# A change to a kernel

A Trainium2 kernel in raw Bass. Each change is traced through the code before it is run; then its result is given, and at the end why.

## The inputs

From the reference program:

~~~python
kernel_name = 'mk_vit_tower_d1_tok_img768_r4_f00210'
~~~

The reference program's inputs, by name, type and shape:

~~~text
x: float32 [16, 3, 64, 64]
L0_tok_W0: float32 [64, 48]
L0_tok_b0: float32 [64]
L0_tok_W1: float32 [64, 192]
L0_tok_b1: float32 [64]
L0_tok_W2: float32 [64, 768]
L0_tok_b2: float32 [64]
L0_tok_Wf: float32 [192, 192]
L0_tok_bf: float32 [192]
L0_tok_idx0: int32 [4096]
L0_tok_idx1: int32 [1024]
L0_tok_idx2: int32 [256]
L0_attn_W_attn: float32 [192, 576]
L0_attn_b_attn: float32 [576]
L0_attn_W_proj: float32 [192, 192]
L0_attn_b_proj: float32 [192]
L0_ffn_weights_in: float32 [21, 192]
L0_ffn_weights_out: float32 [21, 192]
~~~

## The kernel

This version passes the check below. Parts that the changes do not touch are left out, as marked.

~~~python
import concourse.bass as bass
from concourse import mybir
from contextlib import ExitStack
B, CH, IMG = 16, 3, 64
GP, EMB = 16, 64
D = 3 * EMB
S = IMG * IMG // GP
P = 128
TT = S // P
NT = B * TT
H, HS = 12, 16
HALF = D // 2
# ... lines 13 to 22 left out
PARTS = 3
KQ = 6 * HS
KM = KQ + 2
# ... lines 26 to 32 stand in the diff
class Image:
    def __init__(self, pair, off):
        self.pair, self.off = pair, off
        number = off if isinstance(pair, int) else None
        self.first, self.second, self.late, self.last = number == 0, number == 1, number == B - 2, number == B - 1
    def __add__(self, n):
        return Image(self.pair, self.off + n)
    def __sub__(self, n):
        return Image(self.pair, self.off - n)
    def count(self, per, more=0):
        return self.pair * (2 * per) + (self.off * per + more)
def vit_tower_kernel(nc, x0, x1, x2, ix0, ix1, ix2, w0, w1t, w2t, wft, bcol, bf,
# ... lines 45 to 51 left out
    with ctx:
        def sb(name, shape, dt=fp32):
            return ctx.enter_context(nc.sbuf_tensor(name, shape, dt))
        def sem(name):
            return ctx.enter_context(nc.semaphore(name))
# ... lines 57 to 90 left out
        PART = [sb(f"PART{i}", [HALF, 4, S], bf16) for i in range(PARTS)]
        RES = sb("RES", [HALF, 4, S])
        QS = [sb(f"QS{i}", [KM, H, S], bf16) for i in range(RING)]
        KS = [sb(f"KS{i}", [KM, H, S], bf16) for i in range(RING)]
# ... lines 95 to 97 left out
        MT = sb("MT", [2 * HG, G, S], bf16)
# ... lines 99 to 121 left out
        PT = sb("PT", [P, SU, 512])
# ... lines 123 to 137 left out
        ld_first = sem("ld_first")
        g2r_ok = sem("g2r_ok")
        ht_ps, ht_ok = sem("ht_ps"), sem("ht_ok")
        ld_idx, ld_const, ld_interp, ld_z2 = sem("ld_idx"), sem("ld_const"), sem("ld_interp"), sem("ld_z2")
        g2_in, g1_in = sem("g2_in"), sem("g1_in")
        g1r_ok, g0r_ok = sem("g1r_ok"), sem("g0r_ok")
        g0_in = [sem(f"g0_in{t}") for t in range(TT)]
        pe_a, pe_d = sem("pe_a"), sem("pe_d")
        act_a, dve_d = sem("act_a"), sem("dve_d")
        va_init = sem("va_init")
        stat, var_ok, sd_ok, rstd_ok, nmr_ok = sem("stat"), sem("var_ok"), sem("sd_ok"), sem("rstd_ok"), sem("nmr_ok")
        xn_ok, xt_ps, xnt_ok, qk_ps, p0_ok, r_ok, p1_ok, p2_ok = [
            sem(n) for n in ("xn_ok", "xt_ps", "xnt_ok", "qk_ps", "p0_ok", "r_ok", "p1_ok", "p2_ok")]
        stacked = [sem(f"stacked_{w}") for w in "qk"]
        v_ps, v_ok = sem("v_ps"), sem("v_ok")
        s_ps, max_ok, mh_ok, mp_ok, mt_ps, mt_ok = [
            sem(n) for n in ("s_ps", "max_ok", "mh_ok", "mp_ok", "mt_ps", "mt_ok")]
        st_ps, exp_ok, av_ps, ot_ok, m_in, cut_ok, carried = [sem(n) for n in ("st_ps", "exp_ok", "av_ps", "ot_ok", "m_in", "cut_ok", "carried")]
        t1_ps, rc_ok, on_ok, t2_ps, ont_ok, pj_ps, h2_ok = [
            sem(n) for n in ("t1_ps", "rc_ok", "on_ok", "t2_ps", "ont_ok", "pj_ps", "h2_ok")]
        w6_ok, x2p_ok, lgt_ok, lt_ps, ch_ok, cr_ok, cm_ok, c6_ok = [
            sem(n) for n in ("w6_ok", "x2p_ok", "lgt_ok", "lt_ps", "ch_ok", "cr_ok", "cm_ok", "c6_ok")]
        st2_ok, mv2_ok = sem("st2_ok"), sem("mv2_ok")
        ld_ones = sem("ld_ones")
        bpv_ps, bpv_ok, hb_ok = sem("bpv_ps"), sem("bpv_ok"), sem("hb_ok")
        x2_ok, x2t_ps, x2t_ok, lg_ps, lg_ok, ge_ok, tree = [
            sem(n) for n in ("x2_ok", "x2t_ps", "x2t_ok", "lg_ps", "lg_ok", "ge_ok", "tree")]
        co_ok, cot_ps, cot_ok, o_ps, o_ok = [
            sem(n) for n in ("co_ok", "cot_ps", "cot_ok", "o_ps", "o_ok")]
        out_ok = sem("out_ok")
# ... lines 168 to 180 left out
        def _(sp):
            for t, src in ((I2, ix2), (I1, ix1), (I0, ix0)):
                sp.dma_start(t[:, :], src).then_inc(ld_idx, 16)
            sp.dma_start(ID[:, :], identf).then_inc(ld_first, 16)
            for h in range(2):
                sp.dma_start(W2S[h * F2:(h + 1) * F2, :, :],
                             w2t[h * GP // 2 * F2:(h + 1) * GP // 2 * F2, :].rearrange("(g f) e -> f g e", g=GP // 2)).then_inc(ld_first, 16)
            sp.dma_start(W1S[:, :, :], w1t.rearrange("(g f) e -> f g e", g=2)).then_inc(ld_first, 16)
            sp.dma_start(WFS[:, :, :], wft.rearrange("(l e) o -> e l o", l=3)).then_inc(ld_first, 16)
            sp.dma_start(W0S[:, :], w0).then_inc(ld_first, 16)
            sp.dma_start(BC[:, :], bcol).then_inc(ld_first, 16)
            for t, src in ((BFB, bf), (BP, bp)):
                sp.dma_start(t[:, :], src.rearrange("(a n) -> a n", a=1).broadcast_to([P, D])).then_inc(ld_const, 16)
            sp.dma_start(LH[GP * F0:P, :, :].rearrange("k (b t) n -> k b (t n)", b=B),
                         interp.rearrange("k (a n) -> k a n", a=1).broadcast_to([T2 + T1, B, S])).then_inc(ld_interp, 16)
            sp.dma_start(BVC[:, :], bvc).then_inc(ld_const, 16)
            sp.dma_start(BQK[:, :], bqk).then_inc(ld_const, 16)
            sp.dma_start(WQ[:, 0, :], wa[0:P, 0:2 * D]).then_inc(ld_const, 16)
            sp.dma_start(WQ[REST:P, 1, :], wa[P:D, 0:2 * D]).then_inc(ld_const, 16)
            for t, src, c in ((WV, wa, 2 * D), (WP, wp, 0)):
                sp.dma_start(t[:, 0, :], src[REST:D, c:c + D]).then_inc(ld_const, 16)
                sp.dma_start(t[0:REST, 1, :], src[0:REST, c:c + D]).then_inc(ld_const, 16)
            sp.dma_start(WIN[:, :, :], wint.rearrange("(k p) n -> p k n", k=2)).then_inc(ld_const, 16)
            sp.dma_start(WEX, wext).then_inc(ld_const, 16)
            sp.dma_start(SEL[:, :], sel).then_inc(ld_const, 16)
            sp.dma_start(IDB[:, :], identb).then_inc(ld_const, 16)
            sp.dma_start(MASKQ[:, :, :], maskq.rearrange("q (a k) -> q a k", a=1).broadcast_to([P, 4, P])).then_inc(ld_const, 16)
            for i in range(RING):
                sp.dma_start(KS[i][KQ:KM, :, :].rearrange("r h s -> r (h s)"), onesk).then_inc(ld_ones, 16)
            sp.wait_ge(act_a, 6)
# ... lines 211 to 247 stand in the diff
                             HT[:, QD * k:QD * (k + 1), :]).then_inc(out_ok, 16)
            sp.wait_ge(out_ok, 16 * NQ)
        @block.gpsimd
        def _(pool):
# ... lines 252 to 260 left out
            for i in range(VRING):
                pool.memset(VA[i][:, :, :, HS:32], 0.0).then_inc(va_init, 1)
            pool.wait_ge(va_init, VRING)
            for i in range(VRING):
                pool.memset(VA[i][:, :, :, HS:HS + 1], 1.0).then_inc(va_init, 1)
            pool.memset(CARRY[:, :], 0.0).then_inc(va_init, 1)
            pool.wait_ge(va_init, 2 * VRING + 1)
            def low(b, w):
                pool.wait_ge(p1_ok, b.count(2, w + 1))
                pool.tensor_tensor(PART[2][:, 2 * w:2 * w + 2, :], RES[:, 2 * w:2 * w + 2, :], PART[1][:, 2 * w:2 * w + 2, :],
                                   ALU.subtract).then_inc(p2_ok, 1)
            def biased(b):
                pool.wait_ge(xn_ok, b.count(1, 1))
                if b.first:
                    pool.wait_ge(bpv_ok, 1)
                hv = HT[:, TT * b.off:TT * (b.off + 1), :]
                pool.tensor_tensor(hv, hv, BPV[:, :].rearrange("p (a d) -> p a d", a=1).broadcast_to([P, TT, D]), ALU.add).then_inc(hb_ok, 1)
            def causal(b, g, own):
                n = 2 * g + own
                if not (b.first and n == 0):
                    pool.wait_ge(carried, b.count(6, n))
                pool.wait_ge(exp_ok, b.count(SU, 3 * g + 2 + own))
                pool.tensor_tensor(CARRY[:, 1:2], CARRY[:, 0:1], CARRY[:, 0:1], ALU.add).then_inc(carried, 1)
                for r in ([0, 1], [2])[own]:
                    n = 2 if r < 2 else 4
# ... lines 286 to 313 stand in the diff
                pool.wait_ge(nmr_ok, 4 if k < NQ - 1 else 5)
                if k >= XQ:
                    pool.wait_ge(x2t_ps, k - XQ + 1)
# ... lines 317 to 324 left out
        def _(act):
# ... lines 326 to 359 left out
            def front(b):
                act.wait_ge(xt_ps, b.count(1, 1))
                nc.scalar.copy(XNT[:, :, :], BANK[MB][:, :].rearrange("p (k s) -> p k s", k=2)).then_inc(xnt_ok, 1)
            def norm(b):
                act.wait_ge(nmr_ok, 2 if b.off < 2 else 3)
                if not b.first:
                    act.wait_ge(xt_ps, b.count(1))
                for t in range(TT):
                    k = TT * b.off + t
                    ins = nc.scalar.activation(XN[:, t, :], HT[:, k, :], ACT.Identity, bias=NMR[:, k:k + 1], scale=RSTD[:, k:k + 1])
                ins.then_inc(xn_ok, 1)
            def values(b):
                act.wait_ge(v_ps, b.count(1, 1))
                if b.first:
                    act.wait_ge(va_init, 2 * VRING)
                if b.off >= VRING:
                    act.wait_ge(av_ps, (b - VRING + 1).count(3))
                nc.scalar.copy(VA[b.off % VRING][:, :, :, 0:HS], BANK[MA][:, 0:2 * D].rearrange("p (t h d) -> p t h d", t=TT, h=H)).then_inc(v_ok, 1)
            def first_part(b, w):
                act.wait_ge(qk_ps, b.count(2, w + 1))
                if not b.first:
                    act.wait_ge(stacked[w], b.count(6 * 16))
                for m in range(2):
                    ins = nc.scalar.activation(PART[0][:, 2 * w + m, :], BANK[MB][0:HALF, m * S:(m + 1) * S],
                                               ACT.Identity, bias=BQK[:, 2 * w + m:2 * w + m + 1])
                ins.then_inc(p0_ok, 1)
            def middle(b, w):
                act.wait_ge(r_ok, b.count(2, w + 1))
                nc.scalar.copy(PART[1][:, 2 * w:2 * w + 2, :], RES[:, 2 * w:2 * w + 2, :]).then_inc(p1_ok, 1)
            def outputs_t(b):
                act.wait_ge(t2_ps, b.count(1, 1))
                nc.scalar.copy(ONT[:, :, :], BANK[MA][:, :].rearrange("p (k s) -> p k s", k=2)).then_inc(ont_ok, 1)
            def out_group(b, late):
                if not b.first and not late:
                    act.wait_ge(t1_ps, b.count(2))
                if late:
                    act.wait_ge(av_ps, b.count(3, 3))
                    nc.scalar.copy(OT[:, 2, :], BANK[O_BANK[1]][:, 0:S]).then_inc(ot_ok, 1)
                else:
                    act.wait_ge(av_ps, b.count(3, 2))
                    nc.scalar.copy(OT[:, 0:2, :], BANK[O_BANK[0]][:, :].rearrange("p (g s) -> p g s", g=2)).then_inc(ot_ok, 1)
            def exp(b, par, v):
                act.wait_ge(st_ps, b.count(SU, v + 1))
                if not b.first and v % 3 == 0:
                    act.wait_ge(av_ps, (b - 1).count(3, v // 3 + 1))
                nc.scalar.activation(PT[:, v, :], BANK[T_BANK[(SU * par + v) % 2]][:, :], ACT.Exp, scale=SCALE).then_inc(exp_ok, 1)
            def maxima(b, g):
# ... lines 407 to 441 stand in the diff
            for t in range(TT):
                patches_t(t, 0)
                patches_t(t, 1)
# ... lines 445 to 456 left out
            norm(Image(0, 0))
            front(Image(0, 0))
            tokens(1, 4)
            act.wait_ge(ld_const, 16 * N_CONST)
            first_part(Image(0, 0), 0)
            tokens(1, 5)
            tokens(1, 6)
            middle(Image(0, 0), 0)
            first_part(Image(0, 0), 1)
            tokens(1, 7)
            middle(Image(0, 0), 1)
            norm(Image(0, 1))
# ... lines 469 to 480 stand in the diff
            def tokens_t(k):
                act.wait_ge(x2t_ps, k + 1)
                if k >= 2:
# ... lines 484 to 508 left out
            exp(last, 1, 6)
# ... lines 510 to 539 left out
        def _(dve):
# ... lines 541 to 591 left out
            def row_max(b, par, u):
                dve.wait_ge(s_ps, b.count(SU, u + 1))
                if u % 3 == 0 and not b.first:
                    dve.wait_ge(mp_ok, (b - 1).count(G, u // 3 + 1))
                bank = BANK[S_BANK[(SU * par + u) % 2]]
                g, r = u // 3, u % 3
                if r == 0:
                    nc.vector.reduce_max(MX[:, 0, HG * g:HG * (g + 1)], bank[:, :].rearrange("p (h k) -> p h k", h=4), AX.X).then_inc(max_ok, 1)
                else:
                    nc.vector.reduce_max(MX[:, 1, HG * g + 2 * r - 2:HG * g + 2 * r], bank[:, :].rearrange("p (h k) -> p h k", h=2), AX.X).then_inc(max_ok, 1)
            def rest(b, w):
                dve.wait_ge(p0_ok, b.count(2, w + 1))
                if not b.first:
                    dve.wait_ge(p2_ok, (b - 1).count(2, w + 1))
                for m in range(2):
                    ins = nc.vector.scalar_tensor_tensor(RES[:, 2 * w + m, :], BANK[MB][0:HALF, m * S:(m + 1) * S],
                                                         BQK[:, 2 * w + m:2 * w + m + 1], PART[0][:, 2 * w + m, :], ALU.add, ALU.subtract)
                ins.then_inc(r_ok, 1)
            def normalise(b, t):
                dve.wait_ge(t1_ps, b.count(2, t + 1))
                o = BANK[T1_BANK[t]][:, 0:3 * P].rearrange("p (h c) -> p h c", h=H)
                nc.vector.reciprocal(RC[:, t, :], o[:, :, HS]).then_inc(rc_ok, 1)
                dve.wait_ge(rc_ok, b.count(2, t + 1))
                nc.vector.tensor_tensor(ON[:, t, :].rearrange("p (h c) -> p h c", h=H), o[:, :, 0:HS],
                                        RC[:, t, :].rearrange("p (h a) -> p h a", a=1).broadcast_to([P, H, HS]), ALU.mult).then_inc(on_ok, 1)
            def minus_max(b, g):
                dve.wait_ge(max_ok, b.count(SU, 3 * g + 3))
                if not b.first:
                    dve.wait_ge(mt_ps, (b - 1).count(G, g + 1))
                mx = MX[:, :, HG * g:HG * (g + 1)]
                nc.vector.tensor_scalar(MP[:, g, :, 0, :], mx, -1.0, None, ALU.mult).then_inc(mh_ok, 1)
                dve.wait_ge(mh_ok, b.count(G, g + 1))
                nc.vector.scalar_tensor_tensor(MP[:, g, :, 1, :], mx, -1.0, MP[:, g, :, 0, :], ALU.mult, ALU.subtract).then_inc(mp_ok, 1)
            def residual(b):
                dve.wait_ge(pj_ps, b.count(1, 1))
                dve.wait_ge(hb_ok, b.count(1, 1))
                hv = HT[:, TT * b.off:TT * (b.off + 1), :]
                nc.vector.tensor_tensor(hv, BANK[MA][:, 0:2 * D].rearrange("p (t d) -> p t d", t=2), hv, ALU.add).then_inc(h2_ok, 1)
            def residual_statistics(b):
                dve.wait_ge(h2_ok, b.count(1, 1))
                for t in range(TT):
                    nc.vector.bn_stats(ST2[:, t, :], HT[:, TT * b.off + t, :]).then_inc(st2_ok, 1)
# ... lines 634 to 646 stand in the diff
                minus_max(b, 1)
# ... lines 648 to 659 stand in the diff
                    residual_statistics(b - 2)
            patches(0)
            for q in range(B // 2):
# ... lines 663 to 672 left out
            rest(Image(0, 0), 0)
            statistics(1, 5)
            statistics(1, 6)
            rest(Image(0, 0), 1)
# ... lines 677 to 688 left out
            nc.vector.tensor_tensor(WPART[:, 2, :], WR, WPART[:, 1, :], ALU.subtract).then_inc(w6_ok, 1)
            dve.wait_ge(w6_ok, 4)
            nc.vector.tensor_scalar(W6[:, :], WPART[:, 0, :], SEL[:, 0:1], None, ALU.mult).then_inc(w6_ok, 1)
# ... lines 692 to 703 stand in the diff
            rstd(4, slice(0, lim))
            def norm2(k):
                dve.wait_ge(nmr_ok, 4 if k < NQ - 1 else 5)
# ... lines 707 to 782 left out
        def _(pe):
# ... lines 784 to 862 left out
                ins.then_inc(ht_ps, 1)
            def xn_t(b):
# ... lines 865 to 880 stand in the diff
                for m in range(2):
                    nc.tensor.matmul(BANK[MB][0:HALF, m * S:(m + 1) * S], WQ[:, 0, (2 * w + m) * HALF:(2 * w + m + 1) * HALF],
# ... lines 883 to 886 left out
            def values_wait(b):
                pe.wait_ge(xnt_ok, b.count(1, 1))
                if b.first:
                    pe.wait_ge(ht_ok, B)
                elif b.second:
# ... lines 892 to 899 stand in the diff
            def values_narrow(b, t):
                return nc.tensor.matmul(BANK[MA][:, t * D:(t + 1) * D], XNT[0:REST, 0, t * P:(t + 1) * P], WV[0:REST, 1, :],
                                        start=False, stop=True, skip_group_check=True)
            def project_wait(b):
                pe.wait_ge(ont_ok, b.count(1, 1))
                if b.off + 2 < B:
                    pe.wait_ge(mt_ok, G * (b.off + 2) + 1)
# ... lines 907 to 912 left out
            def queries_and_values(b):
                qk_wait(b, 0)
                qk_wide(b, 0)
                values_wait(b)
                values_wide(b)
                for x in range(2):
                    q = qk_narrow(b, 0, x)
                    v = values_narrow(b, x)
                q.then_inc(qk_ps, 1)
                v.then_inc(v_ps, 1)
            def keys_and_project_wide(b, old):
# ... lines 924 to 926 left out
                if old is not None:
                    project_wait(old)
                    project_wide(old)
            def keys_and_project_narrow(b, old):
                for x in range(2):
                    if b is not None:
                        q = qk_narrow(b, 1, x)
                    if old is not None:
                        p = project_narrow(old, x)
                if b is not None:
                    q.then_inc(qk_ps, 1)
                if old is not None:
                    p.then_inc(pj_ps, 1)
            def keys_and_project(b, old):
                keys_and_project_wide(b, old)
                keys_and_project_narrow(b, old)
            def scores(b, par, u):
                n = SU * par + u
                if b.first:
                    if u >= 2:
                        pe.wait_ge(max_ok, u - 1)
                else:
                    pe.wait_ge(max_ok, b.count(SU, u - 1))
                bank = BANK[S_BANK[n % 2]]
                g, r = u // 3, u % 3
                if r == 0:
                    for j in range(HG):
                        h = HG * g + j
                        nc.tensor.matmul(bank[:, j * P:(j + 1) * P], QS[b.off % RING][0:KQ, h, 0:P], KS[b.off % RING][0:KQ, h, 0:P], start=j == 0, stop=False)
                    nc.tensor.matmul(bank[:, :], IDB[:, :], MASKQ[:, :, :].rearrange("p a k -> p (a k)"), start=False, stop=True).then_inc(s_ps, 1)
                else:
                    for j in range(2):
                        h = HG * g + 2 * (r - 1) + j
# ... lines 960 to 981 stand in the diff
                ins.then_inc(mt_ps, 1)
            def scores_t(b, par, v):
                if b.first:
                    if v >= 2:
                        pe.wait_ge(exp_ok, v - 1)
                else:
                    pe.wait_ge(exp_ok, b.count(SU, v - 1))
                bank = BANK[T_BANK[(SU * par + v) % 2]]
                g, r = v // 3, v % 3
                if r == 0:
                    pe.wait_ge(m_in, b.count(G * 16, 16 * (g + 1)))
                if r < 2:
                    for j in range(2):
                        h = HG * g + 2 * r + j
                        ins = nc.tensor.matmul(bank[:, j * S:(j + 1) * S], KS[b.off % RING][:, h, 0:P], QS[b.off % RING][:, h, :], start=j == 0, stop=j == 1)
                else:
                    for j in range(HG):
                        h = HG * g + j
                        ins = nc.tensor.matmul(bank[:, j * P:(j + 1) * P], KS[b.off % RING][:, h, P:S], QS[b.off % RING][:, h, P:S], start=j == 0, stop=j == HG - 1)
                ins.then_inc(st_ps, 1)
            def weighted(b, par, g):
                pe.wait_ge(cut_ok, b.count(SU, 3 * g + 3))
                if g == 0 and not b.first:
                    pe.wait_ge(ot_ok, (b - 1).count(2, 1))
                if g == 2 and not b.first:
                    pe.wait_ge(on_ok, b.count(2))
                if g == 0:
                    pe.wait_ge(v_ok, b.count(1, 1))
                bank = BANK[O_BANK[g // 2]]
                c = (g % 2) * S
                for j in range(4):
                    nc.tensor.matmul(bank[32 * j:32 * j + 32, c:c + S], VA[b.off % VRING][:, 0, 4 * g + j, :],
                                     PT[:, 3 * g + j // 2, (j % 2) * S:(j % 2 + 1) * S], start=True, stop=False, skip_group_check=True)
                for j in range(4):
                    ins = nc.tensor.matmul(bank[32 * j:32 * j + 32, c + P:c + S], VA[b.off % VRING][:, 1, 4 * g + j, :],
                                           PT[:, 3 * g + 2, j * P:(j + 1) * P], start=False, stop=True, skip_group_check=True)
                ins.then_inc(av_ps, 1)
            def out_t(b, t):
                pe.wait_ge(ot_ok, b.count(2, 2))
                if t == 1:
                    pass
                elif b.first:
                    pe.wait_ge(mt_ok, b.count(G, G + 1))
                else:
                    pe.wait_ge(h2_ok, b.count(1))
                for g in range(3):
                    ins = nc.tensor.transpose(BANK[T1_BANK[t]][:, g * P:(g + 1) * P], OT[:, g, t * P:(t + 1) * P], ID[:, :])
                ins.then_inc(t1_ps, 1)
            def on_t(b):
                pe.wait_ge(on_ok, b.count(2, 2))
                for k in range(2):
                    for t in range(TT):
# ... lines 1034 to 1080 stand in the diff
                patches_t(t, 0)
                patches_t(t, 1)
                tokens(t, 0)
# ... lines 1084 to 1091 left out
            xn_t(Image(0, 0))
# ... lines 1093 to 1100 left out
            keys_and_project(Image(0, 0), None)
# ... lines 1102 to 1106 left out
            pe.wait_ge(r_ok, 2)
            nc.tensor.matmul(BANK[7][:, 0:D], BVC[:, 0:1].broadcast_to([P, P]), WP[:, 0, :], start=True, stop=False)
            nc.tensor.matmul(BANK[7][:, 0:D], BVC[0:REST, 1:2].broadcast_to([REST, P]), WP[0:REST, 1, :], start=False, stop=True).then_inc(bpv_ps, 1)
            pe.wait_ge(bpv_ok, 1)
            xn_t(Image(0, 1))
# ... lines 1112 to 1123 stand in the diff
                if k >= 2:
                    pe.wait_ge(x2p_ok, k - 1)
                if k == 0:
                    pe.wait_ge(max_ok, SU * B)
                elif k == 2:
                    pe.wait_ge(exp_ok, SU * B)
# ... lines 1130 to 1136 left out
            def logits(k):
                pe.wait_ge(x2t_ok, 2 * (k + 1))
                if k == 0:
                    pe.wait_ge(mt_ok, G * B)
# ... lines 1141 to 1147 left out
            def logits_back(k):
                pe.wait_ge(lgt_ok, k + 1)
                u = k // (NQ // 2)
                if k % (NQ // 2) == 0:
                    if u == 0:
                        pe.wait_ge(ot_ok, 2 * B - 1)
# ... lines 1154 to 1206 left out
            pe.wait_ge(w6_ok, 4 + PARTS)
# ... lines 1208 to 1235 left out
        by = a.reshape(a.shape[:-1] + (2, H // 2, 2, HS))
# ... lines 1237 to 1270 left out
~~~

## The check

Each version is built for the chip and then run in the instruction-level simulator with its race detector on. The run must end, and the outputs must be finite and agree with the reference within bounds. A version can fail by a data race, a semaphore race, a deadlock, NaN or inf, wrong values, a read of memory that it has not written, or a refusal by the build. The simulator fills memory that was never written with NaN and refuses most reads of bytes that still belong to an earlier tile. The race detector takes semaphore waits and drains, with what follows from them, as order. Queue order serves between TensorE's matmuls and transposes, except in the row-tile case below; on another engine it does not order a compute instruction's write after an earlier compute instruction's read, whatever the distance. It also counts as data races, when nothing orders them, two engines on one PSUM bank and 32-partition quadrant, reads included; two matmuls from different row tiles of one tiling mode into one bank and quadrant; and two Pool instructions in which different Q7 cores both read or both write the same 16 partitions, the cores being counted from each operand's start partition. A wait on an engine's compute instruction covers its earlier compute instructions. Most reads of SBUF or PSUM bytes last written under another tensor's name are refused, padding included.

## Change 1, to the kernel above

~~~diff
--- before.py
+++ after.py
@@ -26,7 +26,7 @@
 G = 3
 HG = H // G
 SU = 9
-VRING, RING = 3, 3
+VRING, RING = 4, 3
 REST = D - P
 SCALE = 0.25
 TERMS = (((0, 1, 2), (3, 4), (5,)), ((0, 3, 5), (1, 4), (2,)))
@@ -211,37 +211,45 @@
             for b in range(B):
                 r = (b % 8) * T2
                 sp.dma_start(RH[GP * F0:GP * F0 + T2, b, :], Z2[r:r + T2, b // 8, :]).then_inc(ld_z2, 16)
-            def step(b, par, has_front, has_own=True):
-                f = b + 1
-                def stack(w, n, dst):
-                    if has_front:
-                        sp.wait_ge((p0_ok, p1_ok, p2_ok)[n], f.count(2, w + 1))
-                        for k in TERMS[w][n]:
-                            sp.dma_start(dst[HS * k:HS * (k + 1), :, :].rearrange("r h s -> r (h s)"),
-                                         PART[n][:, 2 * w:2 * w + 2, :].rearrange("p m s -> p (m s)")).then_inc(stacked[w], 16)
-                def maxima(g):
-                    if has_own:
-                        sp.wait_ge(mt_ok, b.count(G, g + 1))
-                        sp.dma_start(QS[b.off % RING][KQ:KM, HG * g:HG * (g + 1), :],
-                                     MT[:, g, :]).then_inc(m_in, 16)
-                if has_front and b.off >= RING - 1:
-                    sp.wait_ge(st_ps, SU * (b.off - RING + 2))
-                stack(0, 0, QS[f.off % RING])
-                stack(0, 1, QS[f.off % RING])
-                maxima(0)
-                stack(0, 2, QS[f.off % RING])
-                stack(1, 0, KS[f.off % RING])
-                stack(1, 1, KS[f.off % RING])
-                maxima(1)
-                stack(1, 2, KS[f.off % RING])
-                maxima(2)
-            step(Image(0, -1), 1, True, False)
-            step(Image(0, 0), 0, True)
-            step(Image(0, 1), 1, True)
-            for n in range(2, B - 2):
-                step(Image(0, n), n % 2, True)
-            step(Image(0, B - 2), 0, True)
-            step(Image(0, B - 1), 1, False)
+            def stack(f, w, n):
+                sp.wait_ge((p0_ok, p1_ok, p2_ok)[n], f.count(2, w + 1))
+                dst = (QS, KS)[w][f.off % RING]
+                for k in TERMS[w][n]:
+                    sp.dma_start(dst[HS * k:HS * (k + 1), :, :].rearrange("r h s -> r (h s)"),
+                                 PART[n][:, 2 * w:2 * w + 2, :].rearrange("p m s -> p (m s)")).then_inc(stacked[w], 16)
+            def maxima(b, g):
+                sp.wait_ge(mt_ok, b.count(G, g + 1))
+                sp.dma_start(QS[b.off % RING][KQ:KM, HG * g:HG * (g + 1), :], MT[:, g, :]).then_inc(m_in, 16)
+            for w in range(2):
+                for part in range(PARTS):
+                    stack(Image(0, 0), w, part)
+            for w in range(2):
+                for part in range(PARTS):
+                    stack(Image(0, 1), w, part)
+                    if (w, part) == (0, 1):
+                        maxima(Image(0, 0), 0)
+            maxima(Image(0, 0), 1)
+            stack(Image(0, 2), 0, 0)
+            stack(Image(0, 2), 0, 1)
+            stack(Image(0, 2), 0, 2)
+            maxima(Image(0, 0), 2)
+            for part in range(PARTS):
+                stack(Image(0, 2), 1, part)
+            for n in range(1, B):
+                b, f = Image(0, n), Image(0, n + 2)
+                if n + 2 < B:
+                    sp.wait_ge(st_ps, SU * n)
+                    stack(f, 0, 0)
+                maxima(b, 0)
+                if n + 2 < B:
+                    stack(f, 0, 1)
+                    stack(f, 0, 2)
+                    stack(f, 1, 0)
+                maxima(b, 1)
+                if n + 2 < B:
+                    stack(f, 1, 1)
+                    stack(f, 1, 2)
+                maxima(b, 2)
             for k in range(NQ):
                 sp.wait_ge(o_ok, 2 * k + 2)
                 sp.dma_start(out[QD * k * P:QD * (k + 1) * P, :].rearrange("(t p) d -> p t d", p=P),
@@ -286,28 +294,26 @@
                     e = PT[:, 3 * g + r, :].rearrange("p (h q) -> p h q", h=n)[:, :, 0:P]
                     pool.affine_select(out=e, in_=e, compare_op=ALU.is_ge, fill=0.0, base=0,
                                        pattern=[[0, n], [1, P]], channel_multiplier=-1).then_inc(cut_ok, 1)
-            def step(b, has_front, has_back):
-                if has_back:
+            def step(b):
+                f = b + 2
+                if not b.first:
                     causal(b - 1, 2, 0)
-                if has_front:
-                    low(b + 1, 0)
-                if has_back:
+                if f.off < B:
+                    low(f, 0)
+                if not b.first:
                     causal(b - 1, 2, 1)
-                if has_front:
-                    low(b + 1, 1)
                 causal(b, 0, 0)
                 causal(b, 0, 1)
                 biased(b)
+                if f.off < B:
+                    low(f, 1)
                 causal(b, 1, 0)
                 causal(b, 1, 1)
-            low(Image(0, 0), 0)
-            low(Image(0, 0), 1)
-            step(Image(0, 0), True, False)
-            step(Image(0, 1), True, True)
-            for n in range(2, B - 2):
-                step(Image(0, n), True, True)
-            step(Image(0, B - 2), True, True)
-            step(Image(0, B - 1), False, True)
+            for n in range(2):
+                low(Image(0, n), 0)
+                low(Image(0, n), 1)
+            for n in range(B):
+                step(Image(0, n))
             causal(Image(0, B - 1), 2, 0)
             causal(Image(0, B - 1), 2, 1)
             for k in range(2, NQ):
@@ -407,35 +413,58 @@
                 act.wait_ge(mt_ps, b.count(G, g + 1))
                 bank = MA if g == 0 else MB
                 nc.scalar.copy(MT[:, g, :], BANK[bank][0:2 * HG, 0:S // 2].bitcast(bf16)).then_inc(mt_ok, 1)
-            def step(b, par, has_ahead, has_front, has_back, has_old):
+            def first_step():
+                b = Image(0, 0)
+                first_part(b + 1, 0)
+                values(b + 1)
+                maxima(b, 0)
+                middle(b + 1, 0)
+                norm(b + 2)
+                first_part(b + 1, 1)
+                middle(b + 1, 1)
+                maxima(b, 1)
+                front(b + 2)
+                exp(b, 0, 0)
+                norm(b + 3)
+                exp(b, 0, 1)
+                exp(b, 0, 2)
+                first_part(b + 2, 0)
+                values(b + 2)
+                exp(b, 0, 3)
+                middle(b + 2, 0)
+                exp(b, 0, 4)
+                first_part(b + 2, 1)
+                exp(b, 0, 5)
+                middle(b + 2, 1)
+                front(b + 3)
+                maxima(b, 2)
+            def step(b, par):
+                f = b + 2
+                has_front, has_ahead, has_back = f.off < B, f.off + 1 < B, True
                 if has_front:
-                    first_part(b + 1, 0)
-                    values(b + 1)
-                if has_back:
-                    exp(b - 1, 1 - par, 6)
-                    exp(b - 1, 1 - par, 7)
-                    out_group(b - 1, False)
-                    exp(b - 1, 1 - par, 8)
+                    first_part(f, 0)
+                    values(f)
+                exp(b - 1, 1 - par, 6)
+                exp(b - 1, 1 - par, 7)
+                out_group(b - 1, False)
+                exp(b - 1, 1 - par, 8)
                 maxima(b, 0)
                 if has_front:
-                    middle(b + 1, 0)
-                if has_ahead:
-                    norm(b + 2)
-                if has_front:
-                    first_part(b + 1, 1)
-                if has_back:
-                    out_group(b - 1, True)
+                    middle(f, 0)
+                    first_part(f, 1)
+                out_group(b - 1, True)
                 exp(b, par, 0)
                 maxima(b, 1)
                 exp(b, par, 1)
                 if has_front:
-                    middle(b + 1, 1)
+                    middle(f, 1)
+                if has_ahead:
+                    norm(f + 1)
                 exp(b, par, 2)
                 if has_ahead:
-                    front(b + 2)
+                    front(f + 1)
                 exp(b, par, 3)
-                if has_back:
-                    outputs_t(b - 1)
+                outputs_t(b - 1)
                 exp(b, par, 4)
                 maxima(b, 2)
                 exp(b, par, 5)
@@ -469,12 +498,9 @@
             values(Image(0, 0))
             front(Image(0, 1))
             deviations(3, ODD)
-            step(Image(0, 0), 0, True, True, False, False)
-            step(Image(0, 1), 1, True, True, True, False)
-            for n in range(2, B - 2):
-                step(Image(0, n), n % 2, True, True, True, True)
-            step(Image(0, B - 2), 0, False, True, True, True)
-            step(Image(0, B - 1), 1, False, False, True, True)
+            first_step()
+            for n in range(1, B):
+                step(Image(0, n), n % 2)
             last = Image(0, B - 1)
             lim = NT - QD
             deviations(4, slice(0, lim))
@@ -634,13 +660,33 @@
                 dve.wait_ge(st2_ok, b.count(2, 2))
                 for t in range(TT):
                     nc.vector.bn_aggr(MV[:, TT * b.off + t, :], ST2[:, t, :]).then_inc(mv2_ok, 1)
-            def step(b, par, has_ahead, has_front, has_back, has_old):
+            def first_step():
+                b = Image(0, 0)
+                row_max(b, 0, 0)
+                row_max(b, 0, 1)
+                rest(b + 1, 0)
+                row_max(b, 0, 2)
+                minus_max(b, 0)
+                row_max(b, 0, 3)
+                rest(b + 1, 1)
+                row_max(b, 0, 4)
+                row_max(b, 0, 5)
+                minus_max(b, 1)
+                row_max(b, 0, 6)
+                row_max(b, 0, 7)
+                rest(b + 2, 0)
+                row_max(b, 0, 8)
+                minus_max(b, 2)
+                rest(b + 2, 1)
+            def step(b, par):
+                f = b + 2
+                has_front, has_old = f.off < B, b.off >= 2
                 row_max(b, par, 0)
                 row_max(b, par, 1)
                 row_max(b, par, 2)
                 minus_max(b, 0)
                 if has_front:
-                    rest(b + 1, 0)
+                    rest(f, 0)
                 row_max(b, par, 3)
                 row_max(b, par, 4)
                 row_max(b, par, 5)
@@ -648,12 +694,11 @@
                 if has_old:
                     residual(b - 2)
                 if has_front:
-                    rest(b + 1, 1)
+                    rest(f, 1)
                 row_max(b, par, 6)
                 row_max(b, par, 7)
-                if has_back:
-                    normalise(b - 1, 0)
-                    normalise(b - 1, 1)
+                normalise(b - 1, 0)
+                normalise(b - 1, 1)
                 row_max(b, par, 8)
                 minus_max(b, 2)
                 if has_old:
@@ -692,12 +737,9 @@
             for n in range(1, PARTS):
                 dve.wait_ge(w6_ok, 4 + n)
                 nc.vector.scalar_tensor_tensor(W6[:, :], WPART[:, n, :], SEL[:, n:n + 1], W6[:, :], ALU.mult, ALU.add).then_inc(w6_ok, 1)
-            step(Image(0, 0), 0, True, True, False, False)
-            step(Image(0, 1), 1, True, True, True, False)
-            for n in range(2, B - 2):
-                step(Image(0, n), n % 2, True, True, True, True)
-            step(Image(0, B - 2), 0, False, True, True, True)
-            step(Image(0, B - 1), 1, False, False, True, True)
+            first_step()
+            for n in range(1, B):
+                step(Image(0, n), n % 2)
             dve.wait_ge(mv2_ok, 2 * (B - 2))
             lim = NT - QD
             variances(slice(0, lim))
@@ -865,16 +907,20 @@
                 pe.wait_ge(xn_ok, b.count(1, 1))
                 if b.second:
                     pe.wait_ge(r_ok, 2)
+                elif b.off == 2:
+                    pe.wait_ge(mt_ok, 2)
+                elif b.off == 3:
+                    pe.wait_ge(r_ok, 6)
                 elif not b.first:
-                    pe.wait_ge(mt_ok, (b - 2).count(G, 2))
+                    pe.wait_ge(mt_ok, (b - 3).count(G, 2))
                 for k in range(2):
                     for t in range(TT):
                         ins = nc.tensor.transpose(BANK[MB][:, k * S + t * P:k * S + (t + 1) * P], XN[:, t, k * REST:k * REST + P], ID[:, :])
                 ins.then_inc(xt_ps, 1)
             def qk_wait(b, w):
                 pe.wait_ge(xnt_ok, b.count(1, 1))
-                if w == 0 and not (b.first or b.second):
-                    pe.wait_ge(mt_ok, (b - 2).count(G, G))
+                if w == 0 and b.off > 2:
+                    pe.wait_ge(mt_ok, (b - 3).count(G, G))
                 if w == 1:
                     pe.wait_ge(r_ok, b.count(2, 1))
             def qk_wide(b, w):
@@ -892,8 +938,10 @@
                     pe.wait_ge(v_ok, 1)
                 elif b.off == 2:
                     pe.wait_ge(mt_ok, 1)
+                elif b.off == 3:
+                    pe.wait_ge(v_ok, 3)
                 else:
-                    pe.wait_ge(ont_ok, b.off - 2)
+                    pe.wait_ge(ont_ok, b.off - 3)
             def values_wide(b):
                 for t in range(TT):
                     nc.tensor.matmul(BANK[MA][:, t * D:(t + 1) * D], XNT[:, 1, t * P:(t + 1) * P], WV[:, 0, :], start=t == 0, stop=False, skip_group_check=True)
@@ -960,22 +1008,28 @@
                         nc.tensor.matmul(bank[:, j * S:(j + 1) * S], QS[b.off % RING][0:KQ, h, P:S], KS[b.off % RING][0:KQ, h, :], start=j == 0, stop=False)
                     nc.tensor.matmul(bank[:, :].rearrange("p (h k) -> p h k", h=2)[:, :, P:S], IDB[:, :], MASKQ[:, 0:2, :],
                                      start=False, stop=True).then_inc(s_ps, 1)
-            def max_t(b, g, has_ahead=False):
+            def max_t(b, g):
                 pe.wait_ge(mp_ok, b.count(G, g + 1))
                 bank = MA if g == 0 else MB
-                if g == 0 and not b.last:
-                    pe.wait_ge(v_ok, b.count(1, 2))
-                elif g == 0:
-                    pe.wait_ge(ont_ok, (b - 1).count(1))
-                if g == 1 and not b.last:
-                    pe.wait_ge(r_ok, b.count(2, 4))
-                if g == 2 and not b.last:
-                    if has_ahead:
-                        pe.wait_ge(xnt_ok, b.count(1, 3))
+                if g == 0:
+                    if b.first:
+                        pe.wait_ge(v_ok, 2)
+                    elif b.off + 2 < B:
+                        pe.wait_ge(v_ok, b.off + 3)
+                    else:
+                        pe.wait_ge(ont_ok, b.off - 1)
+                elif g == 1:
+                    if b.first:
+                        pe.wait_ge(r_ok, 4)
+                    elif b.off + 2 < B:
+                        pe.wait_ge(r_ok, 2 * (b.off + 3))
+                    else:
+                        pe.wait_ge(mt_ok, b.count(G))
+                else:
+                    if b.off + 3 < B:
+                        pe.wait_ge(xnt_ok, b.off + 4)
                     else:
                         pe.wait_ge(mt_ok, b.count(G, 2))
-                if g > 0 and b.last:
-                    pe.wait_ge(mt_ok, b.count(G, 0 if g == 1 else 2))
                 for t in range(TT):
                     ins = nc.tensor.transpose(BANK[bank][0:2 * HG, t * P // 2:(t + 1) * P // 2].bitcast(bf16),
                                               MP[:, g, t, :, :].rearrange("p a h -> p (a h)"), IDB[:, :])
@@ -1034,47 +1088,73 @@
                         c = (REST, 0)[k]
                         ins = nc.tensor.transpose(BANK[MA][:, k * S + t * P:k * S + (t + 1) * P], ON[:, t, c:c + P], ID[:, :])
                 ins.then_inc(t2_ps, 1)
-            def step(b, par, has_ahead, has_front, has_back, has_old):
-                ahead, old = b + 1 if has_front else None, b - 2 if has_old else None
+            def first_step():
+                b = Image(0, 0)
+                queries_and_values(b + 1)
+                for w in range(2):
+                    pe.wait_ge(stacked[w], 6 * 16)
+                scores(b, 0, 0)
+                scores(b, 0, 1)
+                scores(b, 0, 2)
+                scores(b, 0, 3)
+                max_t(b, 0)
+                keys_and_project(b + 1, None)
+                scores(b, 0, 4)
+                scores(b, 0, 5)
+                scores(b, 0, 6)
+                max_t(b, 1)
+                xn_t(b + 2)
+                scores_t(b, 0, 0)
+                scores_t(b, 0, 1)
+                scores(b, 0, 7)
+                queries_and_values(b + 2)
+                scores_t(b, 0, 2)
+                scores(b, 0, 8)
+                scores_t(b, 0, 3)
+                keys_and_project(b + 2, None)
+                scores_t(b, 0, 4)
+                weighted(b, 0, 0)
+                xn_t(b + 3)
+                max_t(b, 2)
+                scores_t(b, 0, 5)
+            def step(b, par):
+                f = b + 2
+                has_front, has_ahead, has_old = f.off < B, f.off + 1 < B, b.off >= 2
+                ahead, old = f if has_front else None, b - 2 if has_old else None
                 for w in range(2):
                     pe.wait_ge(stacked[w], b.count(6 * 16, 6 * 16))
                 scores(b, par, 0)
                 scores(b, par, 1)
+                scores_t(b - 1, 1 - par, 6)
+                scores_t(b - 1, 1 - par, 7)
+                scores(b, par, 2)
                 if has_front:
-                    queries_and_values(b + 1)
-                scores(b, par, 2)
-                if has_back:
-                    scores_t(b - 1, 1 - par, 6)
-                    scores_t(b - 1, 1 - par, 7)
-                    weighted(b - 1, 1 - par, 1)
+                    queries_and_values(f)
+                weighted(b - 1, 1 - par, 1)
+                scores_t(b - 1, 1 - par, 8)
                 scores(b, par, 3)
-                if has_back:
-                    scores_t(b - 1, 1 - par, 8)
                 max_t(b, 0)
                 scores(b, par, 4)
                 keys_and_project_wide(ahead, old)
                 scores(b, par, 5)
                 if has_front or has_old:
                     keys_and_project_narrow(ahead, old)
-                if has_back:
-                    weighted(b - 1, 1 - par, 2)
+                weighted(b - 1, 1 - par, 2)
                 scores_t(b, par, 0)
                 scores_t(b, par, 1)
                 max_t(b, 1)
                 scores(b, par, 6)
                 scores(b, par, 7)
-                if has_back:
-                    out_t(b - 1, 0)
-                    out_t(b - 1, 1)
+                out_t(b - 1, 0)
+                out_t(b - 1, 1)
                 scores_t(b, par, 2)
                 scores(b, par, 8)
                 if has_ahead:
-                    xn_t(b + 2)
+                    xn_t(f + 1)
                 scores_t(b, par, 3)
-                if has_back:
-                    on_t(b - 1)
+                on_t(b - 1)
                 scores_t(b, par, 4)
-                max_t(b, 2, has_ahead)
+                max_t(b, 2)
                 weighted(b, par, 0)
                 scores_t(b, par, 5)
             for t in range(TT):
@@ -1112,12 +1192,9 @@
             pe.wait_ge(act_a, 17)
             pe.wait_ge(ht_ok, B)
             pe.wait_ge(ld_ones, 16 * RING)
-            step(Image(0, 0), 0, True, True, False, False)
-            step(Image(0, 1), 1, True, True, True, False)
-            for n in range(2, B - 2):
-                step(Image(0, n), n % 2, True, True, True, True)
-            step(Image(0, B - 2), 0, False, True, True, True)
-            step(Image(0, B - 1), 1, False, False, True, True)
+            first_step()
+            for n in range(1, B):
+                step(Image(0, n), n % 2)
             last = Image(0, B - 1)
             def tokens_t(k):
                 pe.wait_ge(x2_ok, k + 1)
~~~

### Trace

1. Hunks in order.
   - Constants: VRING goes 3 to 4, so there is a fourth VA buffer. RING stays 3 (QS, KS).
   - SP: `step` becomes `stack` and `maxima`, with stacking two images ahead. Touches PART, QS, KS, MT, `stacked`, `m_in`, `st_ps`.
   - Pool: `low` now serves image b+2. Touches PART[2], RES, `p2_ok`, `cut_ok`.
   - ACT: `first_step` plus a new `step`. Touches MA, MB, XN, XNT, PART, PT and their semaphores.
   - ACT driver lines: `first_step()`, then images 1 to 15.
   - DVE: `first_step` plus a new `step`, with `rest` two images ahead.
   - DVE driver lines.
   - PE waits in `xn_t`, `qk_wait` and `values_wait`: new thresholds guarding MB and MA.
   - PE `max_t`: new waits on `v_ok`, `r_ok`, `xnt_ok`, `ont_ok`, `mt_ok`.
   - PE `first_step`, `step` and driver lines: a new order.

2. VRING = 4. The Pool loops write `VA[i]` with 4 + 4 memsets plus CARRY, so `va_init` reaches 9. `pool.wait_ge(va_init, 2 * VRING + 1)` asks 9 and ACT asks 8. `values(b)` with b.off >= 4 waits `av_ps` >= 3·(b-3), so image 4 waits 3, meaning all three groups of image 0 are read. The slot reuse is covered. The growth is one fp32 buffer of 2·12·32 elements, 3072 bytes per partition, which is small.

3. SP, first trips. Image 0 stacks, then image 1, with `maxima(Image(0, 0), 0)` after part (0,1). That needs `p1_ok` >= 3, which comes from ACT `middle(b + 1, 0)`. Image 2 goes to ring slot 2, unused before, so no `st_ps` wait is needed. For n = 1, image 3 goes to slot 0 after `st_ps` >= 9, which is all of image 0's `scores_t`. The last of those comes after its `scores` on PE, so the slot is free.

4. PE `first_step`, the opening. `xn_t(0)` and `xn_t(1)` precede it. `queries_and_values(1)` needs `xnt_ok` >= 2, met by `front(Image(0, 1))`. `max_t(b, 0)` needs `v_ok` >= 2, from ACT `values(b + 1)`, which stands before `maxima(b, 0)`. `keys_and_project(b + 1, None)` needs `r_ok` >= 3, from DVE `rest(b + 1, 0)`, which stands after `row_max` 0 and 1 only. `max_t(b, 1)` needs `r_ok` >= 4. DVE `rest(b + 1, 1)` stands after `row_max` 3, whose scores PE issued earlier. This part moves.

5. PE, the middle. `xn_t(2)` needs `mt_ok` >= 2: ACT `maxima(b, 1)` comes after `middle(b + 1, 1)`, so it is reached. `queries_and_values(2)` needs `xnt_ok` >= 3 from `front(b + 2)`, which precedes `exp(b, 0, 0)` on ACT. MA is free at `mt_ok` >= 1. `scores_t` 2 needs `exp_ok` >= 1 and `scores_t` 3 needs 2, and exps 0 and 1 wait only for `st_ps` 1 and 2. On ACT `norm(b + 3)` needs `xt_ps` >= 3, already given by `xn_t(2)`.

6. Second front in `first_step`. ACT `first_part(b + 2, 0)` needs `qk_ps` >= 5 and `stacked[0]` >= 192, image 1's stacking, which SP issues without any later dependency. DVE `rest(b + 2, 0)` stands after `row_max` 7, and PE `scores(b, 0, 7)` stands before `queries_and_values(b + 2)`. It also needs `p2_ok` >= 3 from Pool `low(Image(0, 1), 0)`. So `r_ok` reaches 5, and `keys_and_project(b + 2, None)` gives `qk_ps` 6. `scores_t` 4 needs `exp_ok` >= 3 and gives `st_ps` 5.

7. Does `weighted(b, 0, 0)` pass? It needs `cut_ok` >= 3. Pool stands at `low(2, 0)`, needing `p1_ok` >= 5 from `middle(b + 2, 0)`, which follows `exp(b, 0, 3)`. `exp` 3 needs `st_ps` >= 4, available. Then `causal(0, 0, 0)` and `causal(0, 0, 1)` need `exp_ok` 2 and 3. It passes.

8. `xn_t(b + 3)` needs `xn_ok` >= 4 (`norm(b + 3)`, done) and `r_ok` >= 6. ACT `first_part(b + 2, 1)` stands before `exp(b, 0, 5)`, so `p0_ok` reaches 6. DVE `rest(b + 2, 1)` follows `minus_max(b, 2)`, needing only `scores` 8. So `r_ok` is 6 and `xt_ps` becomes 4. MB now holds image 3's transposed XN.

9. Next on PE stands `max_t(b, 2)`, and after it `scores_t(b, 0, 5)`. In `max_t`, g = 2 and `b.off + 3` = 3 < 16, so `pe.wait_ge(xnt_ok, b.off + 4)` asks for 4. Who gives the fourth `xnt_ok`? Only `front` increments it: `front(0)`, `front(1)`, `front(2)` give 3, and `front(b + 3)` gives 4. In ACT's `first_step` the order is `first_part(b + 2, 1)`, `exp(b, 0, 5)`, `middle(b + 2, 1)`, `front(b + 3)`, `maxima(b, 2)`.

10. What does `exp(b, 0, 5)` wait for? `act.wait_ge(st_ps, b.count(SU, v + 1))` is 0·9 + 6 = 6. `st_ps` is raised once per `scores_t`. Before `max_t(b, 2)` PE has issued v = 0, 1, 2, 3 and 4, so it is 5. The sixth belongs to `scores_t(b, 0, 5)`, behind `max_t(b, 2)` in PE's stream. Each engine runs its own instruction stream, and a wait at its head holds what follows, so ACT cannot reach `front(b + 3)`. PE waits `xnt_ok` 4 from 3; ACT waits `st_ps` 6 from 5. The cycle closes on every schedule.

11. Is the same cycle in the general `step`? There ACT issues `front(f + 1)` after `exp(b, par, 2)` and before `exp(b, par, 5)`, and PE's `max_t(b, 2)` needs it while `scores_t` 3 and 4 come earlier, so that order closes. Only `first_step` is crossed.

12. Could a race be reported before the stop? MB accesses so far are chained through `xnt_ok`, `r_ok` and `mt_ok`. MA goes values(1), `v_ok` 2, max_t, `mt_ok` 1, values(2). PART[0] rewrites follow `stacked` and `r_ok`. XN rewrites follow `xt_ps`. None of these is left open in image 0. ACT `maxima` cannot supply `xnt_ok` or `st_ps`: it raises only `mt_ok`, and `maxima(b, 2)` stands behind the block.

13. The certain fault is the crossed wait in image 0 between `max_t(b, 2)` on PE and `exp(b, 0, 5)` on ACT. The forecast is that the run stops there, with the other engines soon starved.

Verdict before the run: it deadlocks (chance of passing: 3 in 100).

### Result

The version failed with a semaphore race.

~~~text
SemaphoreRace: SP (I-137) increments semaphore 146:m_in from 16 to 32 and is not ordered after PE (I-3818)'s wait for it >= 16, which can be met by SP (I-124) (incremented it to 16) and also by this update: on hardware the wait may pass after either.
~~~

## Trying a fix

PE's wait for `m_in` >= 16 is in `scores_t(b, 0, 0)` of image 0. SP I-124 is the DMA of `maxima(Image(0, 0), 0)`; I-137 is that of `maxima(Image(0, 0), 1)`, 16 to 32. Before change 1, PE ran `scores_t` 0 before `max_t(b, 1)`, so `mt_ok` 2 ordered the second DMA after the wait. PE's `first_step` puts `max_t(b, 1)` first, and SP never awaits the first DMA. Either order suffices; an SP wait for 16 before the second DMA keeps PE's new order. The later `m_in` waits precede the `max_t` that releases the next DMA. Steps 9 and 10 also hold: PE needs `xnt_ok` 4 at `max_t(b, 2)`, ACT needs `st_ps` 6 first. Moving `scores_t(b, 0, 5)` ahead of `max_t(b, 2)` opens the cycle.

~~~diff
--- before.py
+++ after.py
@@ -229,4 +229,5 @@
                     if (w, part) == (0, 1):
                         maxima(Image(0, 0), 0)
+            sp.wait_ge(m_in, 16)
             maxima(Image(0, 0), 1)
             stack(Image(0, 2), 0, 0)
@@ -1116,6 +1117,6 @@
                 weighted(b, 0, 0)
                 xn_t(b + 3)
+                scores_t(b, 0, 5)
                 max_t(b, 2)
-                scores_t(b, 0, 5)
             def step(b, par):
                 f = b + 2
~~~

The increment to 32 now follows the completed DMA that PE's wait counts. The SP wait needs only a DMA already issued, so it closes no cycle. `scores_t(b, 0, 5)` needs `exp_ok` 4, which ACT gives before `exp(b, 0, 5)`; then `st_ps` 6 lets ACT reach `front(b + 3)` and raise `xnt_ok` to 4. Counts are unchanged. The remaining risk is a later fault, likely at the ends or in left-out lines, that these two hid. Chance of passing: 83 in 100.

The patched version passed the check.

The run confirms that the two edits together pass; the patched version was not run on a chip. The SP wait cures the race, since the second DMA is issued only after the first has landed. SP gives up that overlap once, for image 0, and PE's `max_t(b, 2)` moves behind `scores_t(b, 0, 5)`. No run tested the second edit alone. By the printed order, moving `scores_t(b, 0, 0)` ahead of `max_t(b, 1)` would order the increment after the wait too (not run). Moving `max_t(b, 1)` alone behind `scores_t(b, 0, 0)` would not do: `xn_t(b + 2)` stands between them and waits for `mt_ok` 2, which only `max_t(b, 1)` leads to.

## Why change 1 failed

An increment that a wait did not count is safe when it is ordered after that wait, or after the increments that the wait counted. Before the change PE's own order gave the first kind, through `mt_ps` and `mt_ok`; the general `step` still does.

A chip could be harmed (not run): the Trainium skill's DMA page says two in-flight DMAs on one semaphore can meet a wait before the first has landed. On the HWDGE path unused engines' counts are posted at once, so PE could read stale rows `KQ:KM` of QS.

The trace in hindsight. Step 12 went wrong. It asked "Could a race be reported before the stop?" and tested only memory: MB, MA, PART[0] and XN. It assumed that the semaphores were sound. Step 3 likewise followed SP's stacks without counting `m_in`.

Step 5 held the clue: `xn_t(2)` waits `mt_ok` >= 2 on PE before `scores_t` 0, so the value that releases SP's second `maxima` exists before PE reaches its first `m_in` wait.

Steps 9 and 10 recount correctly: the cycle is real by the code, though no run reported it. It lies later than the reported pair, so step 13 ranked it first wrongly. The patched version does not have it: `scores_t(b, 0, 5)` now precedes `max_t(b, 2)` on PE.

To carry over. When a reordering moves a producer's trigger ahead of a consumer's wait, check each semaphore that more than one DMA or engine instruction increments: the next increment must be ordered after the wait on the earlier value, or after the increments which that wait counted. Do this before ranking a later deadlock first.
